# A change to a kernel

A Trainium2 kernel in raw Bass. Each change is traced through the code before it is run; then its result is given, and at the end why.

## The inputs

The reference program's inputs, by name, type and shape:

~~~text
L0_attn_a_x: float32 [8, 512, 256]
L0_attn_a_Wq: float32 [256, 1024]
L0_attn_a_Wk: float32 [256, 2048]
L0_attn_a_Wv: float32 [256, 2048]
L0_attn_a_Wb: float32 [256, 16]
L0_attn_a_Wa: float32 [256, 8]
L0_attn_a_A_log: float32 [8]
L0_attn_a_dt_bias: float32 [8]
L0_attn_a_conv_q_w: float32 [1024, 1, 4]
L0_attn_a_conv_k_w: float32 [2048, 1, 4]
L0_attn_a_conv_v_w: float32 [2048, 1, 4]
L0_attn_a_Wg: float32 [256, 1024]
L0_attn_a_norm_w: float32 [128]
L0_attn_a_Wo: float32 [1024, 256]
L0_attn_b_Wq: float32 [256, 2048]
L0_attn_b_Wk: float32 [256, 512]
L0_attn_b_Wv: float32 [256, 512]
L0_attn_b_Wg: float32 [2048, 4]
L0_attn_b_Wd: float32 [512, 4]
L0_attn_b_Wo: float32 [2048, 256]
L0_ffn_W1: float32 [512, 256]
L0_ffn_b1: float32 [512]
L0_ffn_W2: float32 [512, 512]
L0_ffn_b2: float32 [512]
L0_ffn_W3: float32 [256, 512]
L0_ffn_b3: float32 [256]
~~~

## The kernel

This version passes the check below. Parts that the changes do not touch are left out, as marked.

~~~python
from contextlib import ExitStack
import numpy as np
import concourse.bass as bass
from concourse import mybir
ACT = mybir.ActivationFunctionType
ALU = mybir.AluOpType
F32 = mybir.dt.float32
F32R = mybir.dt.float32r
AX_X = mybir.AxisListType.X
P = 128
B, L, D = 8, 512, 256
KD = D // P
TT = L // P
H = 8
NJ = 2
C = 64
NC = L // C
# ... lines 18 to 23 left out
HKV, G = 4, 4
# ... lines 25 to 37 left out
def constants():
# ... lines 39 to 54 left out
    for i, l in enumerate(LEVELS):
        s = 1 << l
        for n in range(C):
            pair = n // s
            lev[pair * 2 * s:pair * 2 * s + s, i, n] = -1.0
# ... lines 60 to 69 left out
class Chain:
    def __init__(self, eng, sem):
        self.eng, self.sem, self.n, self.base = eng, sem, 0, 0
    def link(self, ins):
        self.n += 1
        ins.then_inc(self.sem, 1)
        self.eng.wait_ge(self.sem, self.base + self.n)
# ... lines 77 to 80 left out
    def turn(self, base, n=0):
        self.base, self.n = base, n
def build_tables(nc, io, sems):
    BH = B * H
    with ExitStack() as ctx:
# ... lines 86 to 128 left out
        def _(sp):
# ... lines 130 to 146 left out
            def turn(b, par, more):
                sp.wait_ge(s["t_xT"], b + 1)
                if more:
                    load_x(b + 2, par)
                sp.wait_ge(s["t_xlo"], b + 2)
                store_rows(b, par)
                store_head(b, par)
                if more or par == 0:
                    load_head(b + 2, par)
# ... lines 156 to 158 left out
            with sp.Fori(0, B // 2 - 1) as pair:
                for par in (0, 1):
                    turn(pair * 2 + par, par, True)
# ... lines 162 to 177 left out
        def _(pool):
# ... lines 179 to 182 left out
            def split_head(h, pair, par):
                pool.wait_ge(s[f"t_wh{par}"], 16 * pair + 16)
                pool.wait_ge(s[f"t_ws{par}"], 32 * pair + 1)
# ... lines 186 to 189 left out
            with pool.Fori(0, H // 2) as pair:
                for par in (0, 1):
                    split_head(pair * 2 + par, pair, par)
            split_head(H, H // 2, 0)
        @block.tensor
        def _(pe):
            pe.wait_ge(s["t_const"], 48)
            with pe.Fori(0, B // 2) as pair:
                for par in (0, 1):
                    b = pair * 2 + par
# ... lines 200 to 222 left out
        def _(act):
# ... lines 224 to 226 left out
            with act.Fori(0, B // 2) as pair:
                for par in (0, 1):
                    b = pair * 2 + par
# ... lines 230 to 233 left out
                    act.wait_ge(s[f"t_out{par}"], 32 * pair + 1)
# ... lines 235 to 249 left out
        def _(dve):
            ch = Chain(dve, s["t_dve"])
            PER = 2 * TT
# ... lines 253 to 255 left out
            with dve.Fori(0, B // 2) as pair:
                for par in (0, 1):
                    b = pair * 2 + par
                    ch.turn(b * PER)
                    dve.wait_ge(s[f"t_x{par}"], 16 * pair + 16)
# ... lines 261 to 274 left out
                    assert PER == ch.n
                    dve.wait_ge(s["t_xhi"], b + 1)
                    V.tensor_tensor(x_lo[par][:], ps_x[:], x_hi[par][:], ALU.subtract).then_inc(s["t_xlo"], 1)
            ch.turn(B * PER)
# ... lines 279 to 305 left out
K0, K1, V0, V1, QB, GB = range(6)
NB = 6
def delta_rule(nc, io, sems):
    with ExitStack() as ctx:
# ... lines 310 to 315 left out
        HC = NC // 2
        QN = 4
# ... lines 318 to 327 left out
        kT = some(QN, "g_kT", [P, L, NJ])
        vT = sb("g_vT", [P, L, NJ])
        qT = sb("g_qT", [P, L])
# ... lines 331 to 349 left out
        S = some(2, "g_S", [P, P])
        R = sb("g_R", [P, P])
# ... lines 352 to 361 left out
        lev = [ps(f"g_lev{i}", [P, HC, P]) for i in (0, 1)]
# ... lines 363 to 366 left out
        UNITS = B * H
        BANK = {K0: r[0], K1: r[1], V0: r[2], QB: r[3], V1: r[2], GB: r[3]}
        TURN = {K0: 0, K1: 1, V0: 2, QB: 3, V1: 4, GB: 5}
        ktr_b, vtr_b, gram_b = (r[0], r[1]), (r[2], r[3]), lev
        kq_b, qtr_b = r[0], r[1]
        dm_b, dmt_b, gam_b = r[3], r[2], r[3]
        def by_chunk(bank, n=P):
            return bank[:].rearrange("p (c n) -> p c n", n=n)
        def half(m, hf):
            return m[:, hf * HC:(hf + 1) * HC, :]
# ... lines 377 to 394 left out
        START = {"d_proj": 1, "d_conv": 1, "d_silu": 2, "d_gate": 2, "d_store": 1, "d_kend": 2, "d_qg": 1, "d_at": 1, "d_on": 1,
                 "d_oT": 1, "d_U": 1, "d_L": 2, "d_bv": 2, "d_qsq": 1, "d_o": 2, "d_TU": 1, "d_zero": 1}
# ... lines 397 to 405 left out
        def _(sp):
# ... lines 407 to 415 left out
            def tables(u, par):
                sp.dma_start(tab[par][:].rearrange("p k c -> p (k c)"), io["tab_d"][:, bass.ds(u, 1), :].rearrange("p a k -> p (a k)")).then_inc(s[f"d_tab{par}"], 16)
            def weights(h, par):
                for i, piece in enumerate((w_hi, w_lo)):
                    sp.dma_start(piece[par][:].rearrange("p k n c -> p (k n) c").bitcast(F32),
                                 io["ws_d"][bass.ds(h, 1), i:i + 1].rearrange("a i p n c -> p (a i n) c")).then_inc(s[f"d_w{par}"], 16)
                sp.dma_start(taps[par][:], io["taps"][bass.ds(h, 1)].rearrange("a p n t -> p (a n) t")).then_inc(s[f"d_w{par}"], 16)
            def turn(u, q, pair, b, hp):
                par = q % 2
                store(u)
                sp.wait_ge(s["d_bv"], 2 * u + 2)
                tables(u + 1, 1 - par)
                sp.wait_ge(s["d_proj"], NB * u + 1)
                sp.wait_ge(s["d_conv"], 5 * u + 1)
# ... lines 430 to 456 left out
            for u in (UNITS, UNITS + 1, UNITS + 2):
                store(u)
            sp.wait_ge(s["d_w0"], 48 * (UNITS // 2 + 1))
            sp.wait_ge(s["d_tab0"], 16 * (UNITS // 2 + 1))
            sp.wait_ge(s["d_x"], 32 * (B + 1))
            sp.wait_ge(s["d_store"], 16 * (UNITS + 3) + 1)
        @block.tensor
        def _(pe):
            M = nc.tensor
            ident = cc["ident"]
            def project(u, par, n, pieces=(0, 1)):
                terms = [(a[par], c, k) for k in range(KD) for a, c in ((w_hi, x_hi), (w_hi, x_lo), (w_lo, x_hi))]
                for i, (a, c, k) in enumerate(terms):
                    if k not in pieces:
                        continue
                    mm = M.matmul(BANK[n][:], a[:, k, n, :], c[:, k, :], start=(i == 0), stop=(i == len(terms) - 1))
                if KD - 1 in pieces:
                    mm.then_inc(s["d_proj"], 1)
            def transposes(bank, src, n, sem):
                dst = by_chunk(bank)
                for c in range(n):
                    mm = M.transpose(dst[:, c, :], src(c), ident)
                mm.then_inc(sem, 1)
            def lev_nu(u, o, li, hf, own):
                l = LEVELS[li]
                if li == 0:
                    pe.wait_ge(s["d_TU"], 32 * u + 1)
                    if own:
                        pe.wait_ge(s["d_L"], 2 * u + 3 + hf)
                else:
                    pe.wait_ge(s["d_Tc"], NT2 * u + 2 * (li - 1) + hf + 1)
                for c in range(HC):
                    src = U[o][:, hf * HC + c, :]
                    if li == NLV - 1 and c:
                        mm = M.matmul(lev[hf][0:C, c, :], Lm[o][C:P, hf * HC + c, 0:C], U[o][C:P, hf * HC + c, :], start=True, stop=True)
                        continue
                    mm = M.matmul(lev[hf][:, c, :], Lm[o][:, hf * HC + c, :], src, start=True, stop=True)
                mm.then_inc(s["d_nu"], 1)
            def lev_un(u, li, hf):
                pe.wait_ge(s["d_nus"], NL2 * u + 2 * li + hf + 1)
                for c in range(HC):
                    rows = C if li == NLV - 1 and c else P
                    mm = M.matmul(lev[hf][0:rows, c, :].rearrange("p (j n) -> p j n", j=2), T[0:rows, hf * HC + c, 0:rows],
                                  nu[0:rows, hf * HC + c, :].unsqueeze(1).to_broadcast([rows, 2, C]), start=True, stop=True)
                mm.then_inc(s["d_un"], 1)
            def lev_T(u, o, li, hf):
                pe.wait_ge(s["d_U"], NL2 * u + 1 + 2 * li + hf + 1)
                for c in range(HC):
                    rows = C if li == NLV - 2 and c else P
                    mm = M.transpose(lev[hf][0:rows, c, 0:rows], U[o][0:rows, hf * HC + c, 0:rows], ident[0:rows, 0:rows])
                mm.then_inc(s["d_T"], 1)
            def spread_end(u):
                pe.wait_ge(s["d_gm"], u + 1)
                M.matmul(dm_b[:], rep[:, 1, :], gsum[:, 1], start=True, stop=True).then_inc(s["d_dm"], 1)
            def spread_read(u):
                M.matmul(dmt_b[:], rep[:, 2, :], gsum[:, 0], start=True, stop=True).then_inc(s["d_dm"], 1)
            def spread_start(u):
                pe.wait_ge(s["d_exp"], 3 * u + 1)
                M.matmul(gam_b[:], rep[:, 0, :], gsum[:, 0], start=True, stop=True).then_inc(s["d_dm"], 1)
            def chain_ks(u, q, c):
                pe.wait_ge(s["d_S"], (NC - 1) * u + c)
                keys = kT[(q + 2) % QN][:].rearrange("p (c t) j -> p c (t j)", c=NC)
                M.matmul(chn[:, 0, :], keys[:, c, :], S[c % 2][:], start=True, stop=True).then_inc(s["d_ks"], 1)
            def chain_u(u, par, c):
                if c == 0:
                    pe.wait_ge(s["d_oT"], u + 1)
                    pe.wait_ge(s["d_U"], NL2 * u + 1)
                else:
                    pe.wait_ge(s["d_R"], (NC - 1) * u + c)
                M.matmul(chn[:, 1, :], U[par][:, c, :], bv[par][:, 0, :] if c == 0 else R[:], start=True, stop=True).then_inc(s["d_u"], 1)
            def chain_s(u, q, c, made):
                if c == 0:
                    pe.wait_ge(s["d_kend"], 2 * made - 1)
                    pe.wait_ge(s["d_qg"], made)
                    pe.wait_ge(s["d_at"], made)
                    pe.wait_ge(s["d_on"], u + 1)
                pe.wait_ge(s["d_us"], NC * u + c + 1)
                if c < NC - 1:
                    M.matmul(chn[:, 2, :], kend[(q + 2) % QN][:, c, :], us[:], start=True, stop=True).then_inc(s["d_ds"], 1)
                dst = ob[:, c // 2, :]
                mm = M.matmul(dst, at[q % 2][:, c, :], us[:], start=(c % 2 == 0), stop=False)
                if c:
                    mm = M.matmul(dst, qg[q % 2][:, c, :], S[c % 2][:], start=False, stop=(c % 2 == 1))
                if c == NC - 1:
                    mm.then_inc(s["d_o"], 1)
            def turn(u, q, pair, b, hp, own=True, inverse=True):
                par = q % 2
# ... lines 544 to 661 stand in the diff
                    pe.wait_ge(s[f"d_w{1 - par}"], 48 * (pair + par) + 48)
                    pe.wait_ge(s["d_at"], u + 2)
                    project(u + 1, 1 - par, K0)
                if inverse:
                    lev_un(u, 2, 0)
                    lev_un(u, 2, 1)
                pe.wait_ge(s["d_on"], u + 2)
                for m in range(TT):
                    mm = M.transpose(chn[:, m, :], on[:, m, :], ident)
                mm.then_inc(s["d_ot"], 1)
            pe.wait_ge(s["d_const"], 32)
            pe.wait_ge(s["d_zero"], 1)
            pe.wait_ge(s["d_rep"], 1)
            spread_end(0)
            spread_read(0)
            spread_start(0)
            pe.wait_ge(s["d_x"], 32)
            pe.wait_ge(s["d_w0"], 48)
            pe.wait_ge(s["d_at"], 1)
            project(0, 0, K0)
            units(pe, turn)
            turn(UNITS, 0, None, None, None, own=False)
            turn(UNITS + 1, 1, None, None, None, own=False, inverse=False)
        @block.scalar
        def _(act):
            A = nc.scalar.activation
            def silu(u, q, n):
                act.wait_ge(s["d_conv"], 5 * u + TURN[n] + 2)
                dst = {K0: kT[q][:, :, 0], K1: kT[q][:, :, 1], V0: vT[:, :, 0], V1: vT[:, :, 1], QB: qT[:]}[n]
                if n == K0:
                    act.wait_ge(s["d_o"], u + 1)
                A(dst, conv[TURN[n] % 2][:], ACT.Silu).then_inc(s["d_silu"], 1)
            def first_tap(u, par, n):
                act.wait_ge(s["d_silu"], 5 * u + TURN[n] + 1)
                act.wait_ge(s["d_proj"], NB * u + 1 + TURN[n] + 1)
                A(conv[TURN[n] % 2][:], BANK[n][:], ACT.Copy, scale=taps[par][:, n, CONV - 1:CONV]).then_inc(s["d_tap"], 1)
            def copy_u(u, c):
                act.wait_ge(s["d_u"], NC * u + c + 1)
                A(us[:], chn[:, 1, :], ACT.Copy).then_inc(s["d_us"], 1)
            def copy_T(u, li, hf):
                act.wait_ge(s["d_T"], NT2 * u + 2 * li + hf + 1)
                if li == NLV - 2:
                    A(half(T, hf)[0:C, :, 0:C], lev[hf][0:C, :, 0:C], ACT.Copy).then_inc(s["d_Tc"], 1)
                else:
                    A(blk(half(T, hf), LEVELS[li], 0), blk(lev[hf][:], LEVELS[li], 0), ACT.Copy).then_inc(s["d_Tc"], 1)
            def decay_end(u):
                act.wait_ge(s["d_dm"], 3 * u + 1)
                A(dm[:].rearrange("p c n -> p (c n)"), dm_b[:], ACT.Exp).then_inc(s["d_exp"], 1)
            def decay_read(u, par):
                act.wait_ge(s["d_dm"], 3 * u + 2)
                A(dmt[par][:].rearrange("p c n -> p (c n)"), dmt_b[:], ACT.Exp).then_inc(s["d_exp"], 1)
            def decay_start(u, par):
                act.wait_ge(s["d_dm"], 3 * u + 3)
                A(gam[par][:], gam_b[:], ACT.Exp).then_inc(s["d_exp"], 1)
            def squares(u, hf):
                act.wait_ge(s["d_ktr"], 2 * u + 1 + hf)
                for c in range(hf * HC, (hf + 1) * HC):
                    ins = A(sq[:, c, :], by_chunk(ktr_b[hf])[:, c - hf * HC, :], ACT.Square, accum_out=ss[:, c:c + 1])
# ... lines 720 to 749 stand in the diff
                copy_u(u, 5)
                if own:
# ... lines 752 to 761 stand in the diff
                    act.wait_ge(s["d_qg"], u + 1)
                    decay_start(u + 1, 1 - par)
                copy_u(u, 7)
                if own:
                    act.wait_ge(s["d_rk2"], u + 1)
                    A(rk[:], rk2[:], ACT.Sqrt).then_inc(s["d_rk"], 1)
                act.wait_ge(s["d_o"], u + 3)
                A(osq[:], ob[:], ACT.Square).then_inc(s["d_osq"], 1)
                if inverse:
                    copy_T(u, 1, 0)
                    copy_T(u, 1, 1)
                act.wait_ge(s["d_oden"], u + 1)
                A(osd[:], oden[:], ACT.Sqrt).then_inc(s["d_osd"], 1)
                if own:
                    act.wait_ge(s["d_qtr"], u + 1)
# ... lines 777 to 787 stand in the diff
        @block.vector
# ... lines 789 to 795 stand in the diff
                for k in range(first, last):
                    tap = taps[par][:, n, CONV - 1 - k:CONV - k]
                    if k == 1:
                        dve.wait_ge(s["d_tap"], 5 * u + TURN[n] + 1)
                    else:
                        dve.wait_ge(ch.sem, ch.base + conv_link[0])
                    ins = V.scalar_tensor_tensor(out=y[:, k:L], in0=x[:, 0:L - k], scalar=tap, in1=y[:, k:L], op0=ALU.mult, op1=ALU.add)
                    if k < CONV - 1:
                        conv_link[0] = ch.mark(ins)
                    else:
                        ins.then_inc(s["d_conv"], 1)
            conv_link = [0]
            def lev_mask(u, li, hf):
                l = LEVELS[li]
                dve.wait_ge(s["d_nu"], NL2 * u + 2 * li + hf + 1)
                mask = packed(levels[:, li, :].unsqueeze(1).to_broadcast([P, HC, C]), l)
                V.tensor_tensor(packed(half(nu, hf), l), blk(lev[hf][:], l, 1), mask, ALU.mult).then_inc(s["d_nus"], 1)
            def lev_add(u, o, li, hf):
                l = LEVELS[li]
                dst = blk(half(U[o], hf), l, 1)
                dve.wait_ge(s["d_un"], NL2 * u + 2 * li + hf + 1)
                rows = C if li == NLV - 1 else P
                V.tensor_tensor(dst[0:rows], dst[0:rows], packed(lev[hf][:, :, 0:C], l)[0:rows], ALU.add).then_inc(s["d_U"], 1)
            def chain_R(u, q, c):
                dve.wait_ge(s["d_ks"], (NC - 1) * u + c)
                V.scalar_tensor_tensor(out=R[:], in0=chn[:, 0, :], scalar=ctab[(q + 2) % QN][:, 0, c:c + 1], in1=bv[q % 2][:, c, :],
                                       op0=ALU.mult, op1=ALU.add).then_inc(s["d_R"], 1)
            def chain_S(u, q, c):
                dve.wait_ge(s["d_ds"], (NC - 1) * u + c + 1)
                if c == 0:
                    ins = V.tensor_copy(S[1][:], chn[:, 2, :])
                else:
                    ins = V.scalar_tensor_tensor(out=S[(c + 1) % 2][:], in0=S[c % 2][:], scalar=ctab[(q + 2) % QN][:, 1, c:c + 1], in1=chn[:, 2, :],
                                                 op0=ALU.mult, op1=ALU.add)
                ins.then_inc(s["d_S"], 1)
            def lower(u, par, hf):
                if hf == 0:
                    dve.wait_ge(s["d_dp"], 2 * u + 2)
                dve.wait_ge(s["d_gram"], 2 * u + 1 + hf)
                V.tensor_tensor(half(Lm[par], hf).rearrange("p c (t j) -> p c t j", j=NJ), gram_b[hf][:].rearrange("p c (t j) -> p c t j", j=NJ),
                                half(dm, hf).unsqueeze(3).to_broadcast([P, HC, C, NJ]), ALU.mult).then_inc(s["d_L"], 1)
            def end_keys(u, q, hf):
# ... lines 838 to 906 stand in the diff
                ch.link(V.tensor_reduce(oss[:], osq[:], AX_X, ALU.add))
                V.scalar_tensor_tensor(out=oden[:], in0=oss[:], scalar=1.0 / P, in1=qden[(q + 2) % QN][:], op0=ALU.mult, op1=ALU.add).then_inc(s["d_oden"], 1)
                if own:
                    dve.wait_ge(s["d_rk"], u + 1)
                    ch.link(V.tensor_tensor(bk[:], rk[:], tab[par][:, 0, :], ALU.mult))
                    for hf in (0, 1):
                        dve.wait_ge(s["d_vtr"], 2 * u + 1 + hf)
                        V.tensor_tensor(half(bv[par], hf), by_chunk(vtr_b[hf]), bk[:, hf * HC:(hf + 1) * HC].unsqueeze(2).to_broadcast([P, HC, P]),
                                        ALU.mult).then_inc(s["d_bv"], 1)
                dve.wait_ge(s["d_osd"], u + 1)
                ch.link(V.reciprocal(orec[:], osd[:]))
                V.tensor_tensor(on[:], ob[:], orec[:].unsqueeze(2).to_broadcast([P, TT, P]), ALU.mult).then_inc(s["d_on"], 1)
                if own:
                    dve.wait_ge(s["d_kq"], u + 1)
                    dve.wait_ge(s["d_dp"], 2 * u + 1)
                    V.tensor_tensor(own_half(at[par]), pairs(by_chunk(kq_b, C)), pairs(dmt[par][:]), ALU.mult).then_inc(s["d_at"], 1)
# ... lines 923 to 928 stand in the diff
                dve.wait_ge(s["d_ot"], u + 1)
                dve.wait_ge(s["d_store"], 16 * u + 17)
                V.scalar_tensor_tensor(out=oT[:], in0=chn[:].rearrange("p m n -> p (m n)"), scalar=norm_w[:], in1=gate[(q + 2) % QN][:],
                                       op0=ALU.mult, op1=ALU.mult).then_inc(s["d_oT"], 1)
                if own:
                    dve.wait_ge(s["d_qsq"], u + 2)
                    V.tensor_scalar(qden[q][:], ssq[:], NORM_GUARD, P * LN_EPS, ALU.max, ALU.mult)
                if own and PER != ch.n:
                    raise ValueError(f"links of one turn: {ch.n}")
            for t in (oT, *kT, *kend, *bv, *U):
                V.memset(t[:], 0.0)
            V.memset(scrap[:, 31:32], 0.0).then_inc(s["d_zero2"], 1)
# ... lines 941 to 949 stand in the diff
            ch = Chain(pool, s["d_sub"])
            STEPS = 2 * (SM - 2) + 2
            def sums(u, pair, par):
                pool.wait_ge(s[f"d_tab{par}"], 16 * pair + 16)
                g = tab[par][:, 4, :].unsqueeze(2).to_broadcast([P, NC, C])
                G.tensor_tensor(gsum[:, 0], g, cc["le"].unsqueeze(1).to_broadcast([P, NC, C]), ALU.mult)
                G.tensor_tensor(gsum[:, 1], g, cc["gt"].unsqueeze(1).to_broadcast([P, NC, C]), ALU.mult).then_inc(s["d_gm"], 1)
            def substitute(u):
                pool.wait_ge(s["d_D"], 16 * u + 16)
                for k in range(1, SM - 1):
                    shape = [NSM, SM - 1 - k, k]
                    rest = small[:, k + 1:SM, 0:k]
                    ch.link(G.tensor_tensor(prod[:, 0:SM - 1 - k, 0:k], small[:, k + 1:SM, k:k + 1].to_broadcast(shape),
                                            small[:, k:k + 1, 0:k].to_broadcast(shape), ALU.mult))
                    ch.link(G.tensor_tensor(rest, rest, prod[:, 0:SM - 1 - k, 0:k], ALU.subtract))
                block_of = lambda name: cc[name][0:NSM].rearrange("p (i j) -> p i j", j=SM)
                ch.link(G.tensor_tensor(prod[:], small[:], block_of("below"), ALU.mult))
                G.tensor_tensor(inv[:, 0], prod[:], block_of("unit"), ALU.add)
                G.tensor_tensor(inv[:, 1], prod[:].rearrange("p i j -> p j i"), block_of("unit"), ALU.add).then_inc(s["d_X"], 1)
            def turn(u, q, pair, b, hp):
                par = q % 2
                ch.turn(u * STEPS)
                bc = lambda a: a.unsqueeze(2).to_broadcast([P, NC, C])
                pool.wait_ge(s["d_exp"], 3 * u + 2)
                G.tensor_tensor(dmt[par][:], dmt[par][:], cc["reach"].unsqueeze(1).to_broadcast([P, NC, C]), ALU.mult).then_inc(s["d_dp"], 1)
                pool.wait_ge(s["d_exp"], 3 * u + 3)
                sums(u + 1, pair + par, 1 - par)
                pool.wait_ge(s["d_rk2"], u + 1)
                ch.link(G.tensor_tensor(bk2[:], tab[par][:, 0, :], rk2[:], ALU.mult))
                G.tensor_tensor(dm[:], dm[:], bc(bk2[:]), ALU.mult).then_inc(s["d_dp"], 1)
                G.tensor_tensor(ctab[q][:, 0, :], tab[par][:, 1, :], rk2[:], ALU.mult)
                G.tensor_tensor(ctab[q][:, 1, :], tab[par][:, 2, :], cc["ones"][:, 0:NC], ALU.mult)
                substitute(u)
                pool.wait_ge(s["d_silu"], 5 * u + 6)
                pool.wait_ge(s["d_o"], u + 3)
                span = lambda t: t[:].rearrange("p (i e n) -> p i e n", e=2, n=C)
                G.tensor_tensor(own_half(qg[par]), span(qT), span(gam[par]), ALU.mult).then_inc(s["d_qg"], 1)
                assert ch.n == STEPS
# ... lines 988 to 1001 left out
D_SEMS = ["d_const", "d_zero", "d_zero2", "d_x", "d_w0", "d_w1", "d_tab0", "d_tab1", "d_store", "d_blank", "d_Ls", "d_D", "d_X", "d_XT", "d_TU", "d_sub",
          "d_proj", "d_tap", "d_rep", "d_gm", "d_dm", "d_exp", "d_conv", "d_silu", "d_gate", "d_ktr", "d_ksq", "d_rk2", "d_rk",
          "d_qtr", "d_qsq", "d_vtr", "d_bv", "d_kq", "d_at", "d_gram", "d_L", "d_dp",
          "d_kend", "d_qg", "d_nu", "d_nus", "d_un", "d_U", "d_T", "d_Tc",
          "d_ks", "d_R", "d_u", "d_us", "d_ds", "d_S", "d_o", "d_osq", "d_oden", "d_osd", "d_on", "d_ot", "d_oT", "d_dve"]
def feed_forward(nc, io, sems, p, src, dst, delta_out):
    with ExitStack() as ctx:
# ... lines 1009 to 1079 left out
            def turn(b, par, first, more):
                if more == 2:
                    sp.wait_ge(s["xb"], b + 1)
                    sp.wait_ge(s["xn"], b + 1)
                    load(b + 2, par)
                    if delta_out:
                        sp.wait_ge(s["o_lo"], H * b + 2 * H)
                        load_heads(b + 2)
                if not first:
                    store(b - 1, 1 - par)
# ... lines 1090 to 1138 left out
            def turn(b, par, first, more):
                if first:
                    pe.wait_ge(s["w_lo"], READY["w1_in"])
                layer_one(b, first)
                if first:
                    pe.wait_ge(s["w_lo"], READY["w3_in"])
                else:
                    layer_three(b - 1)
                if more and delta_out:
                    project_out(b + 1, first)
                pe.wait_ge(s["h1_lo"], N1 * b + N1)
                for n in range(N2):
                    if more and n == N2 - 1:
                        turn_rows(b + 1)
                    layer_two(n)
# ... lines 1154 to 1161 left out
        def _(act):
# ... lines 1163 to 1208 left out
            def split(i):
                pair, raw, name = weights[i]
                act.wait_ge(s[name], 16)
                A(flat(pair[0]), raw[:, 0:pair[0].shape[1] * pair[0].shape[2]], ACT.Copy).then_inc(s["w_hi"], 1)
# ... lines 1213 to 1229 left out
        def _(dve):
            V = nc.vector
            ch = Chain(dve, s["dve"])
            ADD = 2 if delta_out else 0
            PER = TT + 1 + TT + ADD
            def norm(b, par):
                ch.turn(b * PER)
# ... lines 1237 to 1253 left out
                assert ch.n == PER
# ... lines 1255 to 1292 left out
            def split(i):
                pair, raw, _ = weights[i]
                dve.wait_ge(s["w_hi"], i + 1)
                V.tensor_tensor(flat(pair[1]), raw[:, 0:pair[0].shape[1] * pair[0].shape[2]], flat(pair[0]), ALU.subtract).then_inc(s["w_lo"], 1)
# ... lines 1297 to 1310 left out
        def _(pool):
            G = nc.gpsimd
# ... lines 1313 to 1319 left out
            def turn(b, par, first, more):
                if more:
                    keep(b + 1, 1 - par, first)
# ... lines 1323 to 1328 left out
def attention(nc, io, sems, src, dst):
    with ExitStack() as ctx:
# ... lines 1331 to 1340 left out
        NQ, NK = HKV * G, HKV
# ... lines 1342 to 1344 left out
        LAST = B * HKV - 1
# ... lines 1346 to 1359 left out
        kT, v = two("kT", [P, L]), two("v", [P, TT, NK * P])
        vt_hi, vt_lo = (sb(f"vt_{i}", [TAIL, NK * P], F32R) for i in ("hi", "lo"))
        qT, pr = two("qT", [P, L]), two("pr", [P, TT, L])
# ... lines 1363 to 1452 left out
        def _(pe):
# ... lines 1454 to 1484 left out
            def scores(t, g, tp_, fresh=False):
                j = G * t + g
                pe.wait_ge(s["qT"], j + 1)
                if g == 0:
                    pe.wait_ge(s["kT"], t + 1)
                for i in range(TT):
                    if not (fresh and i < 2):
                        pe.wait_ge(s["lg"], TT * j + i - 1)
                    M.matmul(sc[i % 2][:, 0:width(i)], qT[g % 2][:, i * P:(i + 1) * P], kT[tp_][:, 0:width(i)], start=True, stop=True).then_inc(s["sc"], 1)
# ... lines 1494 to 1532 left out
            def turn(b, bp, n, t, begin, more):
# ... lines 1534 to 1539 left out
                pe.wait_ge(s["qT"], G * t + 2)
# ... lines 1541 to 1565 left out
                if nxt:
# ... lines 1567 to 1569 left out
                    pe.wait_ge(s["qT"], G * t + 3)
                    key(t + 1, there, nb)
                scores(t, 2, here)
                if nxt:
                    pe.wait_ge(s["kT"], t + 2)
                else:
                    pe.wait_ge(s["qT"], G * t + 3)
# ... lines 1577 to 1593 left out
                if nxt:
                    pe.wait_ge(s["qT"], G * t + 4)
# ... lines 1596 to 1604 left out
                if nxt:
                    scores(t + 1, 0, there)
                    pe.wait_ge(s["qT"], G * t + 5)
# ... lines 1608 to 1635 left out
            pe.wait_ge(s["kT"], 1)
# ... lines 1637 to 1643 left out
            pe.wait_ge(s["qT"], 1)
# ... lines 1645 to 1647 left out
            values(LAST, HKV - 1, 3, 1)
            pe.wait_ge(s["wo1"], 8 * B * HKV)
            pe.wait_ge(s["xadd"], 2 * LAST)
            project_out(LAST, 1, 0)
            pe.wait_ge(s["xadd"], 2 * LAST + 1)
            project_out(LAST, 1, 1)
        @block.scalar
        def _(act):
# ... lines 1656 to 1674 left out
            def key(t, tp_):
                act.wait_ge(s["k"], t + 1)
                A(kT[tp_][:], pa[:], ACT.Copy).then_inc(s["kT"], 1)
# ... lines 1678 to 1741 left out
            head_out(LAST, 1, 3)
        @block.vector
        def _(dve):
# ... lines 1745 to 1747 left out
            PER, PRO = 3 * G, 7
# ... lines 1749 to 1794 left out
            def query(t, g):
                dve.wait_ge(s["q"], G * t + g + 1)
                V.tensor_copy(qT[g % 2][:], pa[:]).then_inc(s["qT"], 1)
# ... lines 1798 to 1816 left out
            def normalise(t, g):
                ch.turn(PER * t, 3 * g)
# ... lines 1819 to 1913 left out
            add_out(LAST, 1, 0)
            add_out(LAST, 1, 1)
# ... lines 1916 to 1928 left out
            def turn(b, bp, n, t, begin, more):
                nxt = more or n < HKV - 1
                nb = 1 - bp if n == HKV - 1 else bp
                if nxt:
                    if not begin:
                        pool.wait_ge(s["lg"], G * TT * t)
                    else:
                        pool.wait_ge(s["gd"], 1)
                    spread(1 - n % 2, (n + 1) % HKV, nb, 8 * b - 8 * bp + 16 if n < HKV - 1 else 8 * b + 8 * bp + 16)
            spread(0, 0, 0, 16)
            loop(pool, turn)
ATTN_SEMS = ["xl", "x0", "x1", "in", "w", "wv", "wo0", "wo1", "out0", "out1", "kept", "kb0", "kb1",
             "gd", "gd_hi", "gd_lo", "tr", "x_hi", "x_lo", "gt", "gc", "sig", "keep", "vp", "v", "vtp", "vt_hi", "vt_lo", "w_hi", "w_lo", "wv_hi", "wv_lo",
             "mv", "std", "xn", "k", "kT", "q", "qT", "sc", "lg", "ex", "nrm", "ptr", "pta", "ptv", "pv", "oT", "fl", "ftr", "frow",
# ... lines 1943 to 1950 left out
def build(nc, io):
    for names, stage in STAGES:
        with ExitStack() as ctx:
            sems = {n: ctx.enter_context(nc.semaphore(n)) for n in names}
            stage(nc, io, sems)
            if stage is not STAGES[-1][1]:
# ... lines 1957 to 2008 left out
~~~

## The check

Each version is built for the chip and then run in the instruction-level simulator with its race detector on. The run must end, and the outputs must be finite and agree with the reference within bounds. A version can fail by a data race, a semaphore race, a deadlock, NaN or inf, wrong values, a read of memory that it has not written, or a refusal by the build. The simulator fills memory that was never written with NaN and refuses most reads of bytes that still belong to an earlier tile. The race detector takes semaphore waits and drains, with what follows from them, as order. Queue order serves between TensorE's matmuls and transposes, except in the row-tile case below; on another engine it does not order a compute instruction's write after an earlier compute instruction's read, whatever the distance. It also counts as data races, when nothing orders them, two engines on one PSUM bank and 32-partition quadrant, reads included; two matmuls from different row tiles of one tiling mode into one bank and quadrant; and two Pool instructions in which different Q7 cores both read or both write the same 16 partitions, the cores being counted from each operand's start partition. A wait on an engine's compute instruction covers its earlier compute instructions. Most reads of SBUF or PSUM bytes last written under another tensor's name are refused, padding included.

## Change 1, to the kernel above

~~~diff
--- before.py
+++ after.py
@@ -544,118 +544,121 @@
                 o = 1 - par
                 made = u + 1 if inverse else u
                 keys = lambda x: x[:].rearrange("p (c t) j -> p c (t j)", c=NC)
-                chain_u(u, par, 0)
-                if own:
-                    pe.wait_ge(s["d_qsq"], u + 1)
-                    project(u, par, K1)
-                chain_s(u, q, 0, made)
-                if own:
-                    pe.wait_ge(s["d_bv"], 2 * u + 1)
-                    project(u, par, V0, (0,))
-                chain_ks(u, q, 1)
-                if own:
-                    project(u, par, V0, (1,))
-                chain_u(u, par, 1)
-                if own:
-                    pe.wait_ge(s["d_bv"], 2 * u + 2)
-                    project(u, par, QB, (0,))
-                chain_s(u, q, 1, made)
-                if own:
-                    project(u, par, QB, (1,))
-                chain_ks(u, q, 2)
-                if own:
-                    pe.wait_ge(s["d_silu"], 5 * u + 4)
-                    transposes(ktr_b[0], lambda c: keys(kT[q])[:, c, :], HC, s["d_ktr"])
-                chain_u(u, par, 2)
-                if own:
-                    transposes(ktr_b[1], lambda c: keys(kT[q])[:, HC + c, :], HC, s["d_ktr"])
                 def gram(hf):
                     for c in range(HC):
                         k = keys(kT[q])[:, hf * HC + c, :]
                         mm = M.matmul(gram_b[hf][:, c, :], k, k, start=True, stop=True)
                     mm.then_inc(s["d_gram"], 1)
-                chain_s(u, q, 2, made)
-                if own:
-                    gram(0)
-                chain_ks(u, q, 3)
-                if own:
-                    gram(1)
-                chain_u(u, par, 3)
-                if own:
-                    pe.wait_ge(s["d_conv"], 5 * u + 4)
-                    project(u, par, V1, (0,))
-                chain_s(u, q, 3, made)
-                if own:
-                    project(u, par, V1, (1,))
-                chain_ks(u, q, 4)
-                if own:
-                    pe.wait_ge(s["d_conv"], 5 * u + 5)
-                    project(u, par, GB, (0,))
-                chain_u(u, par, 4)
-                if own:
-                    project(u, par, GB, (1,))
-                chain_s(u, q, 4, made)
-                if inverse:
-                    lev_nu(u, o, 0, 0, own)
-                chain_ks(u, q, 5)
-                if inverse:
-                    lev_nu(u, o, 0, 1, own)
-                if own:
-                    pe.wait_ge(s["d_gate"], u + 3)
-                    spread_end(u + 1)
-                chain_u(u, par, 5)
-                if inverse:
-                    lev_un(u, 0, 0)
-                chain_s(u, q, 5, made)
-                if inverse:
-                    lev_un(u, 0, 1)
-                chain_ks(u, q, 6)
-                if inverse:
-                    lev_T(u, o, 0, 0)
-                    lev_T(u, o, 0, 1)
-                if own:
-                    pe.wait_ge(s["d_conv"], 5 * u + 6)
-                    spread_read(u + 1)
-                chain_u(u, par, 6)
-                if own:
-                    spread_start(u + 1)
                 def read_out(hf):
                     dst = by_chunk(kq_b, C)
                     for c in range(hf * HC, (hf + 1) * HC):
                         mm = M.matmul(dst[:, c, :], keys(kT[q])[:, c, :], qT[:, c * C:(c + 1) * C], start=True, stop=True)
                     return mm
-                if inverse:
-                    lev_nu(u, o, 1, 0, own)
-                chain_s(u, q, 6, made)
-                if inverse:
-                    lev_nu(u, o, 1, 1, own)
-                chain_ks(u, q, 7)
+                if own:
+                    pe.wait_ge(s["d_qsq"], u + 1)
+                    project(u, par, K1)
+                chain_u(u, par, 0)
+                if own:
+                    pe.wait_ge(s["d_bv"], 2 * u + 1)
+                    project(u, par, V0, (0,))
+                chain_s(u, q, 0, made)
+                if own:
+                    project(u, par, V0, (1,))
+                chain_ks(u, q, 1)
+                if own:
+                    pe.wait_ge(s["d_bv"], 2 * u + 2)
+                    project(u, par, QB, (0,))
+                chain_u(u, par, 1)
+                if own:
+                    project(u, par, QB, (1,))
+                chain_s(u, q, 1, made)
+                if own:
+                    pe.wait_ge(s["d_silu"], 5 * u + 4)
+                    transposes(ktr_b[0], lambda c: keys(kT[q])[:, c, :], HC, s["d_ktr"])
+                chain_ks(u, q, 2)
+                if own:
+                    transposes(ktr_b[1], lambda c: keys(kT[q])[:, HC + c, :], HC, s["d_ktr"])
+                chain_u(u, par, 2)
+                if own:
+                    gram(0)
+                chain_s(u, q, 2, made)
+                if own:
+                    gram(1)
+                chain_ks(u, q, 3)
+                if own:
+                    pe.wait_ge(s["d_conv"], 5 * u + 4)
+                    project(u, par, V1, (0,))
+                chain_u(u, par, 3)
+                if own:
+                    project(u, par, V1, (1,))
+                chain_s(u, q, 3, made)
+                if own:
+                    pe.wait_ge(s["d_conv"], 5 * u + 5)
+                    project(u, par, GB, (0,))
+                chain_ks(u, q, 4)
+                if own:
+                    project(u, par, GB, (1,))
+                chain_u(u, par, 4)
                 if own:
                     pe.wait_ge(s["d_silu"], 5 * u + 6)
                     pe.wait_ge(s["d_kend"], 2 * u + 3)
+                    pe.wait_ge(s["d_ksq"], 2 * u + 1)
                     read_out(0)
+                chain_s(u, q, 4, made)
+                if own:
+                    read_out(1).then_inc(s["d_kq"], 1)
+                chain_ks(u, q, 5)
+                if inverse:
+                    lev_nu(u, o, 0, 0, own)
+                chain_u(u, par, 5)
+                if inverse:
+                    lev_nu(u, o, 0, 1, own)
+                chain_s(u, q, 5, made)
+                if inverse:
+                    lev_un(u, 0, 0)
+                chain_ks(u, q, 6)
+                if inverse:
+                    lev_un(u, 0, 1)
+                if own:
+                    pe.wait_ge(s["d_gate"], u + 3)
+                    spread_end(u + 1)
+                chain_u(u, par, 6)
+                if own:
+                    pe.wait_ge(s["d_conv"], 5 * u + 6)
+                    spread_read(u + 1)
+                if inverse:
+                    lev_T(u, o, 0, 0)
+                chain_s(u, q, 6, made)
+                if inverse:
+                    lev_T(u, o, 0, 1)
+                if own:
+                    spread_start(u + 1)
+                if inverse:
+                    lev_nu(u, o, 1, 0, own)
+                chain_ks(u, q, 7)
+                if inverse:
+                    lev_nu(u, o, 1, 1, own)
                 chain_u(u, par, 7)
                 if inverse:
                     lev_un(u, 1, 0)
                 chain_s(u, q, 7, made)
                 if inverse:
                     lev_un(u, 1, 1)
-                if own:
-                    read_out(1).then_inc(s["d_kq"], 1)
-                if inverse:
-                    lev_T(u, o, 1, 0)
-                    lev_T(u, o, 1, 1)
                 if own:
                     pe.wait_ge(s["d_silu"], 5 * u + 7)
                     pe.wait_ge(s["d_exp"], 3 * u + 6)
                     transposes(vtr_b[0], lambda c: keys(vT)[:, c, :], HC, s["d_vtr"])
+                if inverse:
+                    lev_T(u, o, 1, 0)
+                    lev_T(u, o, 1, 1)
+                if own:
                     transposes(vtr_b[1], lambda c: keys(vT)[:, HC + c, :], HC, s["d_vtr"])
+                    pe.wait_ge(s["d_kend"], 2 * u + 4)
+                    pe.wait_ge(s["d_ksq"], 2 * u + 2)
+                    transposes(qtr_b, lambda m: qT[:, m * P:(m + 1) * P], TT, s["d_qtr"])
                 if inverse:
                     lev_nu(u, o, 2, 0, own)
                     lev_nu(u, o, 2, 1, own)
-                if own:
-                    pe.wait_ge(s["d_kend"], 2 * u + 4)
-                    transposes(qtr_b, lambda m: qT[:, m * P:(m + 1) * P], TT, s["d_qtr"])
                 if own:
                     if hp * QN + q == H - 1:
                         pe.wait_ge(s["d_x"], 32 * b + 64)
@@ -720,30 +723,26 @@
                 ins.then_inc(s["d_ksq"], 1)
             def turn(u, q, pair=None, b=None, hp=None, own=True, inverse=True):
                 par = q % 2
-                if own:
-                    act.wait_ge(s[f"d_w{par}"], 48 * pair + 48)
-                    first_tap(u, par, K0)
                 copy_u(u, 0)
                 if own:
                     first_tap(u, par, K1)
-                copy_u(u, 1)
-                if own:
                     silu(u, q, K0)
                     first_tap(u, par, V0)
+                copy_u(u, 1)
                 if own:
                     silu(u, q, K1)
-                copy_u(u, 2)
-                if own:
                     first_tap(u, par, QB)
                     squares(u, 0)
+                copy_u(u, 2)
+                if own:
                     squares(u, 1)
+                    silu(u, q, V0)
                 copy_u(u, 3)
                 if own:
-                    silu(u, q, V0)
+                    silu(u, q, QB)
                     first_tap(u, par, V1)
                 copy_u(u, 4)
                 if own:
-                    silu(u, q, QB)
                     act.wait_ge(s["d_proj"], NB * u + 1 + NB)
                     act.wait_ge(s["d_oT"], u + 1)
                     A(gate[q][:], BANK[GB][:], ACT.Silu).then_inc(s["d_gate"], 1)
@@ -752,10 +751,9 @@
                     silu(u, q, V1)
                     act.wait_ge(s["d_L"], 2 * u + 4)
                     decay_end(u + 1)
+                copy_u(u, 6)
                 if inverse:
                     copy_T(u, 0, 0)
-                copy_u(u, 6)
-                if inverse:
                     copy_T(u, 0, 1)
                 if own:
                     decay_read(u + 1, 1 - par)
@@ -777,11 +775,15 @@
                     for m in range(TT):
                         ins = A(sqq[:, m, :], by_chunk(qtr_b)[:, m, :], ACT.Square, accum_out=ssq[:, m:m + 1])
                     ins.then_inc(s["d_qsq"], 1)
+                    act.wait_ge(s[f"d_w{1 - par}"], 48 * (pair + par) + 48)
+                    first_tap(u + 1, 1 - par, K0)
                     A(tiny[:], tiny[:], ACT.Silu)
             act.wait_ge(s["d_zero"], 1)
             decay_end(0)
             decay_read(0, 0)
             decay_start(0, 0)
+            act.wait_ge(s["d_w0"], 48)
+            first_tap(0, 0, K0)
             units(act, turn)
             turn(UNITS, 0, own=False)
             turn(UNITS + 1, 1, own=False, inverse=False)
@@ -789,7 +791,7 @@
         def _(dve):
             V = nc.vector
             ch = Chain(dve, s["d_dve"])
-            PER = 14
+            PER, PRE = 14, 1
             LAST = 2
             def convolve(u, par, n, first, last):
                 y, x = conv[TURN[n] % 2], BANK[n]
@@ -838,69 +840,68 @@
                 V.tensor_tensor(half(kend[q], hf), by_chunk(ktr_b[hf]), tab[q % 2][:, 3, hf * HC:(hf + 1) * HC].unsqueeze(2).to_broadcast([P, HC, P]),
                                 ALU.mult).then_inc(s["d_kend"], 1)
             def turn(u, q, pair=None, b=None, hp=None, own=True, inverse=True, base=None):
-                ch.turn(u * PER if base is None else base)
+                ch.turn(u * PER + PRE if base is None else base)
+                conv_link[0] = 0
                 par = q % 2
                 o = 1 - par
                 if own:
-                    dve.wait_ge(s[f"d_w{par}"], 48 * pair + 48)
-                    convolve(u, par, K0, 1, 2)
+                    convolve(u, par, K0, 2, 4)
+                    convolve(u, par, K1, 1, 2)
                 chain_S(u, q, 0)
                 if own:
-                    convolve(u, par, K0, 2, 4)
+                    convolve(u, par, K1, 2, 3)
                 chain_R(u, q, 1)
                 if own:
-                    convolve(u, par, K1, 1, 3)
+                    convolve(u, par, K1, 3, 4)
+                    convolve(u, par, V0, 1, 2)
                 chain_S(u, q, 1)
                 if own:
-                    convolve(u, par, K1, 3, 4)
+                    convolve(u, par, V0, 2, 3)
                 chain_R(u, q, 2)
                 if own:
-                    convolve(u, par, V0, 1, 3)
+                    convolve(u, par, V0, 3, 4)
+                    convolve(u, par, QB, 1, 2)
                 chain_S(u, q, 2)
                 if own:
-                    convolve(u, par, V0, 3, 4)
-                chain_R(u, q, 3)
-                if own:
-                    convolve(u, par, QB, 1, 3)
+                    convolve(u, par, QB, 2, 3)
                     dve.wait_ge(s["d_ksq"], 2 * u + 2)
                     ch.link(V.tensor_scalar(ss[:], ss[:], NORM_GUARD, None, ALU.max))
                     V.reciprocal(rk2[:], ss[:]).then_inc(s["d_rk2"], 1)
+                chain_R(u, q, 3)
+                if own:
+                    convolve(u, par, QB, 3, 4)
+                    dve.wait_ge(s[f"d_tab{par}"], 16 * pair + 16)
+                    end_keys(u, q, 0)
                 chain_S(u, q, 3)
                 if own:
-                    convolve(u, par, QB, 3, 4)
+                    end_keys(u, q, 1)
                 chain_R(u, q, 4)
-                if own:
-                    convolve(u, par, V1, 1, 2)
-                chain_S(u, q, 4)
                 if own:
                     lower(u, par, 0)
                     lower(u, par, 1)
+                chain_S(u, q, 4)
+                if own:
+                    convolve(u, par, V1, 1, 2)
                 chain_R(u, q, 5)
                 if own:
                     convolve(u, par, V1, 2, 3)
                 if inverse:
                     lev_mask(u, 0, 0)
+                chain_S(u, q, 5)
+                if inverse:
                     lev_mask(u, 0, 1)
-                chain_S(u, q, 5)
-                if inverse:
-                    lev_add(u, o, 0, 0)
                 if own:
                     convolve(u, par, V1, 3, 4)
                 chain_R(u, q, 6)
                 if inverse:
+                    lev_add(u, o, 0, 0)
                     lev_add(u, o, 0, 1)
-                if own:
-                    dve.wait_ge(s[f"d_tab{par}"], 16 * pair + 16)
-                    end_keys(u, q, 0)
                 chain_S(u, q, 6)
                 if inverse:
                     lev_mask(u, 1, 0)
                 chain_R(u, q, 7)
                 if inverse:
                     lev_mask(u, 1, 1)
-                if own:
-                    end_keys(u, q, 1)
-                if inverse:
                     lev_add(u, o, 1, 0)
                     lev_add(u, o, 1, 1)
                 dve.wait_ge(s["d_osq"], u + 1)
@@ -923,6 +924,9 @@
                 if inverse:
                     lev_mask(u, 2, 0)
                     lev_mask(u, 2, 1)
+                if own:
+                    dve.wait_ge(s[f"d_w{1 - par}"], 48 * (pair + par) + 48)
+                    convolve(u + 1, 1 - par, K0, 1, 2)
                 if inverse:
                     lev_add(u, o, 2, 0)
                     lev_add(u, o, 2, 1)
@@ -941,9 +945,12 @@
             dve.wait_ge(s["d_zero"], 1)
             dve.wait_ge(s["d_const"], 32)
             V.tensor_copy(rep[:], const[:, CONSTS["ones"][0]:CONSTS["gt_rep"][1]].rearrange("p (n k) -> p n k", n=3)).then_inc(s["d_rep"], 1)
+            ch.turn(0)
+            dve.wait_ge(s["d_w0"], 48)
+            convolve(0, 0, K0, 1, 2)
             units(dve, turn)
             turn(UNITS, 0, own=False)
-            turn(UNITS + 1, 1, own=False, inverse=False, base=UNITS * PER + LAST)
+            turn(UNITS + 1, 1, own=False, inverse=False, base=UNITS * PER + PRE + LAST)
         @block.gpsimd
         def _(pool):
             G = nc.gpsimd
~~~

### Trace

1. Hunks in order.
   - PE `turn`: K1 projected before `chain_u(u, par, 0)`; projections, key transposes, gram, read-out, levels and spreads slide along the chain; both `read_out` halves move before the levels; waits on `d_ksq` added. Banks r[0..3], lev[0..1], chn, ob.
   - Act `turn`: K0's first tap leaves the start; copies, silus, squares and `copy_T` reordered.
   - Act tail: `first_tap(u + 1, 1 - par, K0)` at the turn's end, plus one before the loop.
   - DVE: `PRE = 1`; bases shift by 1; K0's k=1 tap moves to the previous turn; end keys, `lower`, masks and adds reordered.
   - DVE tail: `convolve(u + 1, 1 - par, K0, 1, 2)`, its prologue, and the last base.

2. `d_dve` counts. The prologue runs `ch.turn(0)` and one mark: `d_dve` = 1. Turn 0 has base 0·14+1 = 1 and `conv_link[0] = 0`, so K0's k=2 waits for 1, exactly the k=1 tap. Marks per own turn: K0 k=2 (1), K1, V0, QB, V1 (2 each, 8), next K0 k=1 (1), and links for ss, oss, bk, orec (4): 14 = PER. Turn 1 has base 15, and its k=2 waits for 15 = 1+14. Turn 64 has base 897 with two links (LAST = 2), and turn 65 has base 899. The body of `mark` is left out; its use implies one increment and a returned count. QB's split by the ss link is harmless, since `conv_link` keeps the k=2 mark.

3. The hoisted tap writes conv[0]. V1 of turn u uses conv[4 % 2] = conv[0], and so does K0 of u+1. `first_tap(u+1, K0)` waits `d_silu` ≥ 5u+6. With START 2 that is QB's silu; V1's is 5u+7. Can Act overwrite conv[0] with V1's silu read unordered? Act's queue gives no order for that. The tap also waits `d_proj` ≥ 6(u+1)+2 = 6u+8. PE counts: 1 at start, K0(0) makes 2, then K1, V0, QB, V1, GB of turn u reach 6u+7, and K0(u+1) is 6u+8. Before that projection PE passes `pe.wait_ge(s["d_silu"], 5 * u + 7)` ahead of `vtr_b[0]`. The order follows through PE.

4. Taps and weights of u+1. Both engines wait `d_w{1-par}` at 48(pair+par)+48, as PE does. At u=63 that is 48·33 on `d_w0`, which SP's closing wait also expects, so the extra K0(64) has its weights. SP waits `d_conv` 5u+1 before the part left out; K0's `d_conv` increment (k=3) stays in its own turn, so that count keeps its meaning. The final tap and mark feed no output.

5. r[0]. K0(u+1) is written after `d_at` u+2, read by Act after `d_proj`, then by DVE after `d_tap` 5u+6. The key transposes next reuse r[0] and r[1] at `d_silu` 5u+4 (K1's silu), after both convolutions. `read_out(0)` reuses r[0] after `d_kend` 2u+3 (START 2, first half) and `d_ksq` 2u+1 (squares of half 0): both readers are done. `end_keys` has no wait of its own, but DVE has waited `d_ksq` 2u+2, so Act's reads do not meet DVE's. The queries take r[1] after 2u+4 and 2u+2.

6. r[2] and r[3]. V0 waits `d_bv` 2u+1 and QB 2u+2, the previous value halves. V1 waits `d_conv` 5u+4 (V0 read out), GB 5u+5 (QB). `spread_end` waits `d_gate` u+3, `spread_read` waits V1's 5u+6, and `spread_start` waits `d_exp` 3u+4. The value transposes wait `d_exp` 3u+6, which is all three decays of u+1.

7. lev banks. Gram follows `chain_u(u, par, 0)`, whose `d_U` wait covers all adds of turn u-1. `lev_nu` at level 0 waits `d_L` 2u+3+hf, so `lower` has read each bank. Mask, un, add, T and copy alternate through `d_nu`, `d_nus`, `d_un`, `d_U`, `d_T`, `d_Tc`. The partial-row matmuls of `lev_T(1)`, `lev_nu(2)` and `lev_un(2)` share banks, but waits on `d_Tc` and `d_nus` lie between row tiles.

8. The chain's bank chn. `chain_ks` waits `d_S`, `chain_u` waits `d_R`, `chain_s` waits `d_us`; each follows the reader of the preceding slice. The interleaved projections use other banks and start only at i=0, so accumulation groups stay intact; the Trainium skill's page on PSUM confines a `first_mm` clear to its own bank.

9. An early `d_kq`: can DVE overwrite at[par] while `chain_s` reads it? at(u) follows `d_osq` u+1 on DVE; Act's `osq` waits `d_o` u+3, the last chain matmul. Closed. bv[par] is likewise written after that. kend[q] was last read in turn u-2, covered by the chain waits. Pool's last reads of rk2 in turn u-1 precede qg, and `chain_s(u, 0)` waits `d_qg` u+1 before DVE's S0, so the earlier rk2 write is ordered too. qT's rewrite by `silu(QB)` after `copy_u(u, 3)` follows the same wait.

10. Deadlock, first half. K1 needs only the previous queries; `copy_u(0)` then lets Act tap K1; DVE finishes K0 and K1's k=1, then S0. Act's `silu(K0)` and V0 tap come before `copy_u(1)`, and V0 is complete before `chain_ks(1)`. PE's 5u+4 needs K1's k=3, after R1. Act's squares 0 before `copy_u(2)` need transposes issued before `chain_ks(2)`. DVE's `d_ksq` 2u+2 before R3 needs squares 1, which follow `copy_u(2)`; PE has issued their transposes before `chain_u(2)`. PE's 5u+5 needs QB k=3 just after R3. No cycle.

11. Deadlock, middle and end. `lower` before S4 needs gram (before `chain_ks(3)`) and `d_dp` 2u+2, whose Pool inputs are rk2, tables of u+1 and older decays. `lev_nu(0,0)` precedes `chain_u(5)`, matching mask(0,0) before S5; mask(0,1) precedes R6. Act's `decay_end` before `copy_u(6)` needs `spread_end`, issued before `chain_u(6)`. PE's 5u+6 is met by V1's k=3 before R6. `copy_T(0,0)` after `copy_u(6)` feeds `lev_nu(1,0)` after `chain_s(6)`. `decay_start` before `copy_u(7)` needs `spread_start`, issued before `chain_u(7)`. At the end, at precedes mask 2, K0(u+1) precedes `lev_un(2)`, Act taps, DVE runs k=1, then the adds. Every wait points to issued work.

12. Ends. The prologue tap waits `d_silu` 1 (START 2) and `d_proj` 2; PE's project(0) needs `d_rep`, issued earlier on DVE. Turns 64 and 65 skip the own blocks consistently on all three engines. SP lines 430 to 456 (the U and T transfers among them) are left out; no printed line shows them tied to a moved increment.

13. Forecast: no fault is found. The riskiest new access is the hoisted K0 tap over conv[0], whose `d_silu` wait is one short; PE's wait on 5u+7 before the K0 projection closes it. The remaining doubt is the unseen SP waits. The version should pass.

Verdict before the run: it passes the check (chance of passing: 85 in 100).

### Result

The version failed with a data race.

~~~text
PsumBankConflict: PSUM bank conflict (core 0): PE WRITE(g_r2) and the earlier Activation READ(g_r2) both use PSUM bank 4, partitions 0-31, and nothing orders them: the earlier instruction is Activation instruction #42 and engine PE is only synchronized with Activation instructions through #41.
Prior Instruction I-7374 : ACT Activation wait:S[d_dm]>=2 out=[dt.float32@g_dmt0_set:[[512, 128], [1, 512]]] in=[dt.float32@g_r2_set:[[512, 128], [1, 512]], 0, 1, 0] func=ActivationFunctionType.Exp  update:S[d_exp]++1
Current Instruction I-1669 :  PE Matmult wait:S[d_bv]>=R[PE_tmp_1666] out=[dt.float32@g_r2_set:[[512, 128], [1, 512]]] in=[dt.float32r@g_x_hi_set:[[1024, 128], [1, 512]], dt.float32r@g_w_hi0_set+256:[[1536, 128], [1, 128]]] start_tensor_calc=True stop_tensor_calc=False tile_size=(128, 128) tile_position=(0, 0) 
~~~

## Trying a fix

The message sets PE's `project(0, 0, V0, (0,))`, which writes r[2] behind a `d_bv` wait, against Activation #42, which is `decay_read(0, 0)`: its Exp reads `dmt_b`, also r[2], and waits `d_dm` 2. PE knows Activation only through #41, `decay_end(0)`, whose `d_exp` 1 `spread_start(0)` waited for. In turn 0 the wait `d_bv` 2*0+1 is already met by START 2. The old code ran `chain_s(u, q, 0, made)` first; its `d_us` wait covered `copy_u(0, 0)`, which Act issues after all three decays. Change 1 moved V0's first piece ahead of it. Later turns are safe through `d_exp` 3u+6 before the value transposes. A repair can supply that wait for unit 0: `d_exp` 3, the same formula at u = -1. The PE prologue is the place, since only unit 0 lacks it. It also covers r[3], which QB meets only after `chain_s(0)`.

~~~diff
--- before.py
+++ after.py
@@ -682,4 +682,5 @@
             pe.wait_ge(s["d_w0"], 48)
             pe.wait_ge(s["d_at"], 1)
+            pe.wait_ge(s["d_exp"], 3)
             project(0, 0, K0)
             units(pe, turn)
~~~

`d_exp` reaches 3 only when `decay_start(0, 0)` ends, and `decay_read(0, 0)` comes before it on Act, so both prologue reads of r[2] and r[3] precede V0. No cycle arises: PE has issued all three spreads, and Act runs its decays before it waits for K0's projection. The fourth increment needs a later spread by PE, so the count is safe. No link or bank changes. The remaining risk is a fault in later turns, chiefly from SP lines left out, which this one hid. Chance of passing: 82 in 100.

The patched version passed the check.

The run shows that the race is gone, and the check reports no second fault; the patched version was not run on a chip. It cures the fault, with a little more order than V0 needs: `d_exp` 2 would cover r[2], and the wait also holds back K0's and K1's projections, so their overlap with the prologue Exps is given up. An untried narrower place is `pe.wait_ge(s["d_exp"], 3 * u + 2)` before V0. The reorder stays whole.

## Why change 1 failed

The rule is the check's: two engines on one PSUM bank and 32-partition quadrant need an order between them, reads included. Before the change the order came from `chain_s(u, q, 0, made)`, ahead of V0: its `d_us` wait needs `copy_u(0, 0)`, and a wait on an engine's compute instruction covers its earlier compute instructions, the prologue Exps among them. The waits that PE still passes in turn 0 before V0 belong to K1, `chain_u` 0 and V0 itself, and START values meet those.

On a chip nothing orders the pair either. The Trainium skill's PSUM page says overlap of such accesses raises `PSUM_COLLISION` and spoils reads, and V0 could overwrite unread data; whether they overlap is not run.

The trace in hindsight. Step 6 went wrong: "V0 waits `d_bv` 2u+1 and QB 2u+2, the previous value halves." In turn 0 there are no previous value halves: `"d_bv": 2` makes both waits pass at once. The step then credited `d_exp` 3u+6 with covering the decays of u+1, which is right for turns after 0, but never asked what covers the decays of turn 0.

Step 12 visited the prologue and checked only the K0 tap and `d_rep`. Listing PE's waits from `spread_read(0)` to the first V0 matmul, each against its START value, would have shown the gap.

Step 10 listed the new order but only for deadlock; it did not ask what the `d_us` wait of `chain_s` 0 had been protecting. Step 13 therefore named the conv[0] access as the riskiest; the printed waits do close that one.

To carry over. When a reorder moves a PSUM access ahead of a wait, recheck turn 0 with the semaphores' start values: a steady-state wait that is already met there may have left the passed wait as the only order against another engine's prologue access to that bank.
